# A change to a kernel

A Trainium2 kernel in Tile for eight cores. Each change is traced through the code before it is run; then its result is given, and at the end why.

## The inputs

From the reference program:

~~~python
kernel_name = 'mk_xattn_ffn_d1_seqx_r4_5dd2bf'
~~~

The reference program's inputs, by name, type and shape, before any split over the cores:

~~~text
x: bfloat16 [4, 1024, 256]
ctx_1024: bfloat16 [4, 154, 256]
L0_xattn_Wq: bfloat16 [256, 256]
L0_xattn_bq: bfloat16 [256]
L0_xattn_Wk: bfloat16 [256, 256]
L0_xattn_bk: bfloat16 [256]
L0_xattn_Wv: bfloat16 [256, 256]
L0_xattn_bv: bfloat16 [256]
L0_xattn_Wo: bfloat16 [256, 256]
L0_xattn_bo: bfloat16 [256]
L0_ffn_router_w: bfloat16 [256, 8]
L0_ffn_router_b: bfloat16 [8]
L0_ffn_expert_up: bfloat16 [8, 1024, 256]
L0_ffn_expert_down: bfloat16 [8, 256, 1024]
~~~

## The kernel

This version passes the check below.

~~~python
from concourse import bass, mybir
BF = mybir.dt.bfloat16
F32 = mybir.dt.float32
F16 = mybir.dt.float16
I32 = mybir.dt.int32
U32 = mybir.dt.uint32
ACTF = mybir.ActivationFunctionType
ALU = mybir.AluOpType
AX = mybir.AxisListType
ENG = mybir.EngineType
GROUP = [list(range(8))]
T, D, H, S, E = 512, 256, 16, 154, 8
HT = 256
NS = 512
EPS = 1e-5
CORES = ("core_a", "core_b", "hbm")
def input_shard_spec():
    return {
        "x": (("core_a", "core_b"), "hbm", None),
        "ctx_1024": (("core_a", "core_b"), None, None),
        "L0_ffn_expert_up": (None, CORES, None),
        "L0_ffn_expert_down": (None, None, CORES),
    }
def kernel(tc, ins, outs):
    nc = tc.nc
    out = outs[0]
    V, A, P, G = nc.vector, nc.scalar, nc.tensor, nc.gpsimd
    with tc.sbuf_pool(name="sb", bufs=1) as sb, tc.psum_pool(name="ps", bufs=1) as ps:
        def b1(shape, dt, name):
            return ps.tile(shape, dt, tag="b1", bufs=4, name=name)
        def b2(shape, dt, name):
            return ps.tile(shape, dt, tag="b2", bufs=2, name=name)
        wall = sb.tile([128, 4, 8, 2, 512], BF, name="wall")
        obig = sb.tile([128, 8, 4, D], BF, name="obig")
        with tc.collective(replica_groups=GROUP, shared_outs=[wall[:], obig[:]], sems=7) as cc:
            with tc.manual_schedule(engines={ENG.PE, ENG.Activation, ENG.DVE, ENG.Pool, ENG.SP}):
                body(tc, nc, ins, out, V, A, P, G, sb, b1, b2, wall, obig, cc)
def body(tc, nc, ins, out, V, A, P, G, sb, b1, b2, wall, obig, cc):
    x = sb.tile([128, 4, D], BF, name="x")
    w4 = sb.tile([128, 4, 2, D], BF, name="w4")
    ctx = sb.tile([77, 2, D], BF, name="ctx")
    up = sb.tile([128, 8, D], BF, name="up")
    dn = sb.tile([128, 8, 2, 128], BF, name="dn")
    rows = sb.tile([128, 4, D], BF, name="rows")
    rw = sb.tile([128, 2, E], BF, name="rw")
    rb = sb.tile([128, E], BF, name="rb")
    ident = sb.tile([128, 128], BF, name="ident")
    ones = sb.tile([128, 128], BF, name="ones")
    avg = sb.tile([128, 128], BF, name="avg")
    m8 = sb.tile([128, 8], BF, name="m8")
    m2 = sb.tile([128, 4], BF, name="m2")
    tri = sb.tile([128, 128], BF, name="tri")
    warm = sb.tile([128, 512], BF, name="warm")
    iota = sb.tile([128, NS], F16, name="iota")
    e8 = sb.tile([128, E], F32, name="e8")
    cmin = sb.tile([1, 2, E], F32, name="cmin")
    epst = sb.tile([128, 1], F32, name="epst")
    nhalf = sb.tile([128, 2], F32, name="nhalf")
    econst = sb.tile([128, 1], F32, name="econst")
    cT = sb.tile([128, 2, S], BF, name="cT")
    ct4 = sb.tile([128, 2, 4, 32], BF, name="ct4")
    kT = sb.tile([128, 2, 160], BF, name="kT")
    va = sb.tile([128, H, 17], BF, name="va")
    vt = sb.tile([128, 4, 4, 17], BF, name="vt")
    yes = [sb.tile([128, 2, HT], BF, name="ye%d" % i) for i in range(2)]
    xgs = [sb.tile([128, 2, 768], BF, name="xg%d" % h) for h in range(2)]
    xv = ins["x"][0].rearrange("(n p) d -> p n d", p=128)
    upv = ins["L0_ffn_expert_up"].rearrange("e p d -> p e d")
    dnv = ins["L0_ffn_expert_down"].rearrange("e (p t) f -> p e t f", t=2)
    def load_w(eng, i, nm):
        eng.dma_start(out=w4[:, i], in_=ins["L0_xattn_" + nm].rearrange("(t p) d -> p t d", p=128))
    V.memset(rb[:], 0.0)
    nc.sync.dma_start(out=x[:, 0:2], in_=xv[:, 0:2])
    nc.scalar.dma_start(out=ctx[:], in_=ins["ctx_1024"][0].rearrange("(p t) d -> p t d", t=2))
    load_w(nc.scalar, 0, "Wk")
    load_w(nc.sync, 2, "Wq")
    nc.sync.dma_start(out=up[:, 0:4], in_=upv[:, 0:4])
    nc.sync.dma_start(out=dn[:, 0:4], in_=dnv[:, 0:4])
    load_w(nc.sync, 1, "Wv")
    nc.sync.dma_start(out=x[:, 2:4], in_=xv[:, 2:4])
    nc.sync.dma_start(out=up[:, 4:8], in_=upv[:, 4:8])
    nc.sync.dma_start(out=dn[:, 4:8], in_=dnv[:, 4:8])
    load_w(nc.sync, 3, "Wo")
    nc.sync.dma_start(out=rw[:], in_=ins["L0_ffn_router_w"].rearrange("(t p) e -> p t e", p=128))
    nc.sync.dma_start(out=rb[0:1], in_=ins["L0_ffn_router_b"].rearrange("(o d) -> o d", o=1))
    A.preload_act_table_set("natural_log_exp_and_others")
    V.memset(rows[:], 0.0)
    V.memset(ones[:], 1.0)
    V.memset(avg[:], 1.0 / 128)
    V.memset(warm[:], 0.0)
    V.memset(ident[:], 1.0)
    V.memset(m8[:], 1.0)
    V.memset(m2[:], 1.0)
    V.memset(tri[:], 1.0)
    V.memset(epst[:], EPS)
    V.memset(nhalf[:], -0.5)
    V.memset(econst[:], 2.718281828459045)
    V.memset(cmin[:, 0], 1.0)
    V.memset(cmin[:, 1], 0.0)
    V.memset(kT[:], 0.0)
    V.memset(ct4[:], 0.0)
    V.memset(va[:, :, 16:17], 1.0)
    for i, nm in ((1, "bk"), (0, "bq"), (2, "bv"), (3, "bo")):
        G.dma_start(out=rows[0:1, i], in_=ins["L0_xattn_" + nm].rearrange("(o d) -> o d", o=1))
        if i == 0:
            G.affine_select(out=ident[:], in_=ident[:], compare_op=ALU.is_equal, fill=0.0, base=0,
                            pattern=[[-1, 128]], channel_multiplier=1)
    G.affine_select(out=m8[:], in_=m8[:], compare_op=ALU.is_ge, fill=0.0, base=0,
                    pattern=[[-16, 8]], channel_multiplier=1)
    G.affine_select(out=m8[:], in_=m8[:], compare_op=ALU.is_ge, fill=0.0, base=15,
                    pattern=[[16, 8]], channel_multiplier=-1)
    G.affine_select(out=m2[:], in_=m2[:], compare_op=ALU.is_ge, fill=0.0, base=0,
                    pattern=[[-32, 4]], channel_multiplier=1)
    G.affine_select(out=m2[:], in_=m2[:], compare_op=ALU.is_ge, fill=0.0, base=25,
                    pattern=[[32, 4]], channel_multiplier=-1)
    G.affine_select(out=tri[:], in_=tri[:], compare_op=ALU.is_gt, fill=0.0, base=0,
                    pattern=[[1, 128]], channel_multiplier=-1)
    G.iota(iota[:], pattern=[[1, NS]], base=0, channel_multiplier=0, allow_small_or_imprecise_dtypes=True)
    G.iota(e8[:], pattern=[[1, E]], base=0, channel_multiplier=0, allow_small_or_imprecise_dtypes=True)
    G.tensor_copy(out=vt[:, :, :, 16], in_=m2[:, None, :].to_broadcast([128, 4, 4]))
    def pads():
        for tl in xgs:
            G.memset(tl[:, :, NS:768], 0.0)
        for tl in yes:
            G.memset(tl[:], 0.0)
    wT = sb.tile([128, 4, 2, D], BF, name="wT")
    bcol = sb.tile([128, 4], F32, name="bcol")
    bob = sb.tile([128, 2, 128], BF, name="bob")
    km = sb.tile([128, 2, 8, 128], BF, name="km")
    kt = sb.tile([128, 2, 8, 32], BF, name="kt")
    xT = sb.tile([128, 4, 2, 128], BF, name="xT")
    qT = sb.tile([128, 2, T], BF, name="qT")
    x1 = sb.tile([128, 4, D], F32, name="x1")
    xb = sb.tile([128, 4, D], BF, name="xb")
    lg = sb.tile([128, 4, E], F32, name="lg")
    ob = sb.tile([128, 4, D], BF, name="ob")
    wmine = sb.tile([128, 4, 2, 512], BF, name="wmine")
    hs = [{"ks": (2 * h, 2 * h + 1), "h": h} for h in range(2)]
    def tl(h, shape, dt, nm):
        t_ = sb.tile(shape, dt, name="%s%d" % (nm, h))
        hs[h][nm] = t_
        return t_
    def weight_T(i, copy, ps=b1):
        pt = ps([128, 2, D], BF, "pt")
        for di in range(2):
            for do in range(2):
                P.transpose(pt[:, di, do * 128:(do + 1) * 128], w4[:, i, do, di * 128:(di + 1) * 128], ident[:])
        copy(out=wT[:, i], in_=pt[:])
    def bias_cols(i, dst, copy=V.tensor_copy, wide=None):
        pb = b1([128, 2], F32, "pb")
        for t in range(2):
            P.matmul(pb[:, t:t + 1], lhsT=rows[:, i, t * 128:(t + 1) * 128], rhs=ones[:, 0:1], start=True, stop=True)
        copy(out=dst, in_=pb[:, :, None].to_broadcast([128, 2, wide]) if wide else pb[:])
    def ln_stats(h, src, nm):
        st, mv = tl(h, [128, 2, 6], F32, nm + "st"), tl(h, [128, 2, 2], F32, nm)
        for i, k in enumerate(hs[h]["ks"]):
            V.bn_stats(out=st[:, i], in_=src[:, k])
        for i in range(2):
            V.bn_aggr(out=mv[:, i], in_=st[:, i])
    def rstd1(h):
        rs = tl(h, [128, 2], F32, "rs1")
        if h == 0:
            A.activation(out=rs[:], in_=hs[h]["l1"][:, :, 1], func=ACTF.Ln, bias=epst[:])
            A.activation(out=rs[:], in_=rs[:], func=ACTF.Exp, scale=-0.5)
        else:
            G.tensor_scalar(out=rs[:], in0=hs[h]["l1"][:, :, 1], scalar1=EPS, scalar2=None, op0=ALU.add)
            G.tensor_tensor(out=rs[:], in0=rs[:], in1=nhalf[:], op=ALU.pow)
    def normal(h, eng, src, dst, mv, rs):
        for i, k in enumerate(hs[h]["ks"]):
            eng.tensor_scalar(out=dst[:, k], in0=src[:, k], scalar1=mv[:, i, 0:1], scalar2=rs[:, i:i + 1],
                              op0=ALU.subtract, op1=ALU.mult)
    xn = sb.tile([128, 4, D], BF, name="xn")
    def xn_T(h, copy):
        xnT = tl(h, [128, 2, HT], BF, "xnT")
        pt = b1([128, 2, HT], BF, "pt")
        for i, k in enumerate(hs[h]["ks"]):
            for d in range(2):
                P.transpose(pt[:, d, i * 128:(i + 1) * 128], xn[:, k, d * 128:(d + 1) * 128], ident[:])
        copy(out=xnT[:], in_=pt[:])
    def q_mm(h):
        pq = hs[h]["pq"] = b1([128, 2, HT], F32, "pq")
        for t in range(2):
            for d in range(2):
                P.matmul(pq[:, t], lhsT=wT[:, 2, d, t * 128:(t + 1) * 128], rhs=hs[h]["xnT"][:, d],
                         start=d == 0, stop=d == 1)
    def q_out(h, t, act):
        qs = slice(h * HT, (h + 1) * HT)
        pq = hs[h]["pq"][:, t]
        if act:
            A.activation(out=qT[:, t, qs], in_=pq, func=ACTF.Identity, bias=bcol[:, t:t + 1])
        else:
            V.tensor_scalar(out=qT[:, t, qs], in0=pq, scalar1=bcol[:, t:t + 1], scalar2=None, op0=ALU.add)
    def mask_keys(eng, t, g):
        hsl = slice(4 * g, 4 * g + 4)
        eng.tensor_tensor(out=km[:, t, hsl], in0=kT[:, t, None, 0:128].to_broadcast([128, 4, 128]),
                          in1=m8[:, hsl, None].to_broadcast([128, 4, 128]), op=ALU.mult)
    def mask_tail(eng, t):
        eng.tensor_tensor(out=kt[:, t], in0=kT[:, t, None, 128:160].to_broadcast([128, 8, 32]),
                          in1=m8[:, :, None].to_broadcast([128, 8, 32]), op=ALU.mult)
    def chunk_T(c, copy, ps=b1):
        pt = ps([128, 2, 512], BF, "pt")
        for j in range(2):
            e = 2 * c + j
            for b in range(2):
                P.transpose(pt[:, j, b * 128:(b + 1) * 128], up[:, e, b * 128:(b + 1) * 128], ident[:])
                P.transpose(pt[:, j, 256 + b * 128:384 + b * 128], dn[:, e, b], ident[:])
        copy(out=wmine[:, c], in_=pt[:])
    def chunk_send(c):
        inc = cc.remote_dma_broadcast_einops(
            wall[:, c].rearrange("p r e f -> p r (e f)"), wmine[:, c].rearrange("p e f -> p (e f)"),
            remote_sem=cc.sems[c], repeat="R p f -> S p R f")
        cc.wait_inc(cc.sems[c], inc, acquire=[wall[:, c]])
    def raw_T(h, copy):
        pt = b1([128, 2, 2, 128], BF, "pt")
        for i in range(2):
            for d in range(2):
                P.transpose(pt[:, i, d], x[:, 2 * h + i, d * 128:(d + 1) * 128], ident[:])
        copy(out=xT[:, 2 * h:2 * h + 2], in_=pt[:])
    def values():
        pv = b1([128, 2, D], F32, "pv")
        for i in range(2):
            for d in range(2):
                P.matmul(pv[:, i], lhsT=cT[:, d, 0:128] if i == 0 else ct4[:, d].rearrange("p a b -> p (a b)"),
                         rhs=wT[:, 1, d], start=d == 0, stop=False)
            P.matmul(pv[:, i], lhsT=ones[:], rhs=rows[:, 2], start=False, stop=True)
        V.tensor_copy(out=va[:, :, 0:16], in_=pv[:, 0].rearrange("p (h d) -> p h d", h=H))
        V.tensor_tensor(out=vt[:, :, :, 0:16], in0=pv[:, 1].rearrange("p (g h d) -> p g h d", g=4, h=4),
                        in1=m2[:, None, :, None].to_broadcast([128, 4, 4, 16]), op=ALU.mult)
    def score_pre(h):
        hs[h]["psc"] = b2([128, 4, HT], F32, "psc")
        return hs[h]["psc"][:, 0:2].rearrange("p a b -> p (a b)")
    def score(h, u):
        psc = hs[h].pop("psc", None) or b2([128, 4, HT], F32, "psc")
        for j in range(4):
            if u < 4:
                t = u // 2
                lhsT = km[:, t, (4 * u + j) % 8]
            else:
                t = j // 2
                lhsT = kt[:, t, 4 * (j % 2):4 * (j % 2) + 4].rearrange("p a b -> p (a b)")
            P.matmul(psc[:, j], lhsT=lhsT, rhs=qT[:, t, h * HT:(h + 1) * HT], start=True, stop=True)
        pe = sb.tile([128, 4, HT], BF, tag="pe", bufs=5, name="pe")
        A.activation(out=pe[:], in_=psc[:], func=ACTF.Exp, scale=0.25)
        hs[h]["pe", u] = pe
    def attend(h, u, pavs=None, lhs=None, tiles=(0, 1)):
        if "pav" not in hs[h]:
            hs[h]["pav"] = [b1([128, H, 17], F32, "pav%d" % k) for k in range(2)]
        for k in range(2):
            for j in range(4):
                if u < 4:
                    o, rhs = hs[h]["pav"][k][:, 4 * u + j, :], va[:, 4 * u + j, :]
                else:
                    o, rhs = hs[h]["pav"][k][:, 4 * j:4 * j + 4, :], vt[:, j]
                P.matmul(o, lhsT=hs[h]["pe", u][:, j, k * 128:(k + 1) * 128], rhs=rhs, start=u == 0 and j == 0,
                         stop=(u == 4 and j == 3), skip_group_check=True)
    def norm_sums(h, k):
        if k == 0:
            tl(h, [128, 2, H], F32, "rl")
        V.reciprocal(out=hs[h]["rl"][:, k], in_=hs[h]["pav"][k][:, :, 16])
    def sum_check(h):
        rc, ok = tl(h, [128, 2, H], F32, "rc"), tl(h, [128, 2, H], BF, "ok")
        V.tensor_scalar(out=rc[:], in0=hs[h]["rl"][:], scalar1=1e-20, scalar2=1e20, op0=ALU.max, op1=ALU.min)
        V.tensor_tensor(out=ok[:], in0=rc[:], in1=hs[h]["rl"][:], op=ALU.is_equal)
    def sum_flag(h):
        pf = b1([128, 2 * H], F32, "pf")
        P.matmul(pf[:], lhsT=ones[:], rhs=hs[h]["ok"][:].rearrange("p k h -> p (k h)"), start=True, stop=True)
        fl = tl(h, [1, 1], I32, "fl")
        with nc.allow_low_precision(reason="a count of at most 4096 is exact"):
            V.tensor_reduce(out=fl[:], in_=pf[0:1], axis=AX.X, op=ALU.add)
    def unless_safe(h, gelu):
        good = nc.values_load(hs[h]["fl"][:], engines=[ENG.PE, ENG.Activation, ENG.DVE], min_val=0,
                              max_val=256 * H, skip_runtime_bounds_check_because="a count of at most 4096 rows")
        with tc.If(good < 256 * H):
            if gelu:
                A.preload_act_table_set("natural_log_exp_and_others")
            for i in range(2):
                attend_max(h, i)
                post_pre(h, i)
                post_mm(h, i)
            for i in range(2):
                post_stats(h, i)
            post_aggr(h)
            A.activation(out=hs[h]["rs2"][:], in_=hs[h]["l2"][:, :, 1], func=ACTF.Ln, bias=epst[:])
            A.activation(out=hs[h]["rs2"][:], in_=hs[h]["rs2"][:], func=ACTF.Exp, scale=-0.5)
            post_copy(h, V.tensor_copy)
            if gelu:
                A.preload_act_table_set("gelu_and_others")
    def attend_max(h, i):
        tok = slice((2 * h + i) * 128, (2 * h + i + 1) * 128)
        for c in range(2):
            pm, pt = b2([128, 8, 128], F32, "pm"), b2([128, 8, 32], F32, "pt")
            for g in range(2):
                P.matmul(pm[:, 4 * g:4 * g + 4], lhsT=qT[:, c, tok], rhs=km[:, c, 4 * g:4 * g + 4], start=True,
                         stop=True)
            P.matmul(pt[:], lhsT=qT[:, c, tok], rhs=kt[:, c], start=True, stop=True)
            A.copy(out=sm[:, :, 0:128], in_=pm[:])
            A.copy(out=sm[:, :, 128:S], in_=pt[:, :, 0:26])
            V.tensor_reduce(out=mx[:], in_=sm[:], axis=AX.X, op=ALU.max)
            V.tensor_tensor(out=sm[:], in0=sm[:], in1=mx[:, :, None].to_broadcast([128, 8, S]), op=ALU.subtract)
            V.memset(et[:], 0.0)
            A.activation(out=em[:], in_=sm[:, :, 0:128], func=ACTF.Exp, scale=0.25)
            A.activation(out=et[:, :, 0:26], in_=sm[:, :, 128:S], func=ACTF.Exp, scale=0.25)
            pT = b2([128, 10, 128], BF, "pm")
            for j in range(8):
                P.transpose(pT[:, j], em[:, j], ident[:])
            for j in range(2):
                P.transpose(pT[:, 8 + j], et[:, 4 * j:4 * j + 4].rearrange("p a b -> p (a b)"), ident[:])
            V.tensor_copy(out=eT[:], in_=pT[:])
            pa = b2([128, 8, 17], F32, "pm")
            for j in range(8):
                P.matmul(pa[:, j], lhsT=eT[:, j], rhs=va[:, 8 * c + j], start=j == 0, stop=False, skip_group_check=True)
            for j in range(2):
                P.matmul(pa[:, 4 * j:4 * j + 4], lhsT=eT[:, 8 + j], rhs=vt[:, 2 * c + j], start=False, stop=j == 1,
                         skip_group_check=True)
            V.reciprocal(out=mx[:], in_=pa[:, :, 16])
            V.tensor_tensor(out=hs[h]["ao"][:, i, 8 * c:8 * c + 8], in0=pa[:, :, 0:16],
                            in1=mx[:, :, None].to_broadcast([128, 8, 16]), op=ALU.mult)
        av = hs[h]["ao"][:, i].rearrange("p h d -> p (h d)")
        pT = b2([128, 2, 128], BF, "pm")
        for d in range(2):
            P.transpose(pT[:, d], av[:, d * 128:(d + 1) * 128], ident[:])
        V.tensor_copy(out=hs[h]["aT"][:, i], in_=pT[:])
    sm = sb.tile([128, 8, S], F32, name="sm")
    mx = sb.tile([128, 8], F32, name="mx")
    em = sb.tile([128, 8, 128], BF, name="em")
    et = sb.tile([128, 8, 32], BF, name="et")
    eT = sb.tile([128, 10, 128], BF, name="eT")
    def attn_out(h, k):
        if k == 0:
            tl(h, [128, 2, H, 16], BF, "ao")
        V.tensor_tensor(out=hs[h]["ao"][:, k], in0=hs[h]["pav"][k][:, :, 0:16],
                        in1=hs[h]["rl"][:, k, :, None].to_broadcast([128, H, 16]), op=ALU.mult)
    def attn_T(h, i, copy, ps=b1):
        pt = ps([128, 2, 128], BF, "pt")
        if i == 0:
            tl(h, [128, 2, 2, 128], BF, "aT")
        av = hs[h]["ao"][:, i].rearrange("p h d -> p (h d)")
        for d in range(2):
            P.transpose(pt[:, d], av[:, d * 128:(d + 1) * 128], ident[:])
        copy(out=hs[h]["aT"][:, i], in_=pt[:])
    rw2 = sb.tile([128, 2, 2, E], BF, name="rw2")
    mw2 = sb.tile([128, 3, 2, E], BF, name="mw2")
    rbb = sb.tile([128, E], F32, name="rbb")
    def split(dst, src, shape, nm):
        hi32 = sb.tile(shape, F32, name=nm)
        G.tensor_copy(out=dst[0], in_=src)
        G.tensor_copy(out=hi32[:], in_=dst[0])
        G.tensor_tensor(out=dst[1], in0=src, in1=hi32[:], op=ALU.subtract)
    def router_weights1():
        pr = b1([128, 2, E], F32, "pr")
        for d in range(2):
            P.matmul(pr[:, 0], lhsT=ones[:], rhs=rw[:, d], start=d == 0, stop=d == 1)
        P.matmul(pr[:, 1], lhsT=ones[:], rhs=rb[:], start=True, stop=True)
        rwc = sb.tile([128, 2, E], F32, name="rwc")
        for d in range(2):
            V.scalar_tensor_tensor(out=rwc[:, d], in0=pr[:, 0], scalar=-1.0 / D, in1=rw[:, d],
                                   op0=ALU.mult, op1=ALU.add)
        V.tensor_copy(out=rbb[:], in_=pr[:, 1])
        split((rw2[:, :, 0], rw2[:, :, 1]), rwc[:], [128, 2, E], "rwh")
    def router_weights2():
        pr = b1([128, 3, E], F32, "pr")
        for i in range(2):
            for o in range(2):
                for w in range(2):
                    P.matmul(pr[:, i], lhsT=w4[:, 3, o, i * 128:(i + 1) * 128], rhs=rw2[:, o, w],
                             start=o + w == 0, stop=o + w == 2)
        for o in range(2):
            for w in range(2):
                P.matmul(pr[:, 2], lhsT=bob[:, o], rhs=rw2[:, o, w], start=o + w == 0, stop=o + w == 2)
        mw = sb.tile([128, 3, E], F32, name="mw")
        A.copy(out=mw[:], in_=pr[:])
        split((mw2[:, :, 0], mw2[:, :, 1]), mw[:], [128, 3, E], "mwh")
    def post_pre(h, i):
        if ("po", i) not in hs[h]:
            hs[h]["po", i] = b1([128, D], F32, "po")
        po = hs[h]["po", i]
        P.matmul(po[:], lhsT=ones[:], rhs=rows[:, 3], start=True, stop=False)
        P.matmul(po[:], lhsT=ident[:], rhs=x[:, 2 * h + i], start=False, stop=False)
    def post_mm(h, i):
        po = hs[h]["po", i]
        for d in range(2):
            P.matmul(po[:], lhsT=hs[h]["aT"][:, i, d], rhs=wT[:, 3, d], start=False, stop=d == 1)
    def post_stats(h, i):
        if "l2" not in hs[h]:
            tl(h, [128, 2, 6], F32, "l2st")
            tl(h, [128, 2, 2], F32, "l2")
        V.bn_stats(out=hs[h]["l2st"][:, i], in_=hs[h]["po", i][:])
    def post_aggr(h):
        for i in range(2):
            V.bn_aggr(out=hs[h]["l2"][:, i], in_=hs[h]["l2st"][:, i])
    def post_copy(h, copy):
        for i in range(2):
            copy(out=x1[:, 2 * h + i], in_=hs[h]["po", i][:])
    def post_logits(h):
        pl = hs[h]["pl"] = b1([128, 2, E], F32, "pl")
        for i, k in enumerate(hs[h]["ks"]):
            ops = [(avg[:], mw2[:, 2, w]) for w in range(2)]
            ops += [(xT[:, k, d], rw2[:, d, w]) for d in range(2) for w in range(2)]
            ops += [(hs[h]["aT"][:, i, d], mw2[:, d, w]) for d in range(2) for w in range(2)]
            for n, (l, r) in enumerate(ops):
                P.matmul(pl[:, i], lhsT=l, rhs=r, start=n == 0, stop=n == len(ops) - 1)
    def rstd2(h):
        mv, ve, rs = hs[h]["l2"], tl(h, [128, 2], F32, "ve"), tl(h, [128, 2], F32, "rs2")
        V.tensor_scalar(out=ve[:], in0=mv[:, :, 1], scalar1=EPS, scalar2=None, op0=ALU.add)
        G.tensor_tensor(out=rs[:], in0=ve[:], in1=nhalf[:], op=ALU.pow)
    def normal2(h):
        if h == 0:
            normal(h, G, x1, xb, hs[h]["l2"], hs[h]["rs2"])
            return
        mv, rs, nb = hs[h]["l2"], hs[h]["rs2"], tl(h, [128, 2], F32, "nb")
        V.scalar_tensor_tensor(out=nb[:], in0=mv[:, :, 0], scalar=-1.0, in1=rs[:], op0=ALU.mult, op1=ALU.mult)
        for i, k in enumerate(hs[h]["ks"]):
            A.activation(out=xb[:, k], in_=x1[:, k], func=ACTF.Identity, bias=nb[:, i:i + 1], scale=rs[:, i:i + 1])
    def route(h):
        for i, k in enumerate(hs[h]["ks"]):
            V.scalar_tensor_tensor(out=lg[:, k], in0=hs[h]["pl"][:, i], scalar=hs[h]["rs2"][:, i:i + 1], in1=rbb[:],
                                   op0=ALU.mult, op1=ALU.add)
        srt, idx = tl(h, [128, 2, 8], F32, "srt"), tl(h, [128, 2, 8], U32, "idx")
        for i, k in enumerate(hs[h]["ks"]):
            V.max(out=srt[:, i], in_=lg[:, k])
        for i, k in enumerate(hs[h]["ks"]):
            V.max_index(out=idx[:, i], in_max=srt[:, i], in_values=lg[:, k])
        idf = tl(h, [128, 2, 2], F32, "idf")
        V.tensor_copy(out=idf[:], in_=idx[:, :, 0:2])
        cm = tl(h, [128, 2, 2, 2, E], F32, "cm")
        for w, op in enumerate((ALU.is_equal, ALU.is_gt)):
            V.tensor_tensor(out=cm[:, w], in0=e8[:, None, None, :].to_broadcast([128, 2, 2, E]),
                            in1=idf[:, :, :, None].to_broadcast([128, 2, 2, E]), op=op)
        mk = tl(h, [128, 2, 2, E], BF, "mk")
        V.tensor_tensor(out=mk[:].rearrange("p k w e -> p w k e"), in0=cm[:, :, :, 0], in1=cm[:, :, :, 1], op=ALU.add)
    def route_mm(h):
        mk = hs[h]["mk"]
        pp = hs[h]["pp"] = b1([128, 4, E], F32, "pp")
        P.matmul(pp[:, 2:4], lhsT=ones[:], rhs=mk[:, 0], start=True, stop=False)
        P.matmul(pp[:, 2:4], lhsT=ones[:], rhs=mk[:, 1], start=False, stop=True)
        for k in range(2):
            P.matmul(pp[:, k], lhsT=tri[:], rhs=mk[:, k, 0], start=True, stop=False)
            if k:
                P.matmul(pp[:, k], lhsT=ones[:], rhs=mk[:, 0, 0], start=False, stop=False)
            for k2 in range(2):
                P.matmul(pp[:, k], lhsT=ones[:], rhs=mk[:, k2, 1], start=False, stop=k2 == 1)
    def slots(h):
        pp, cm = hs[h]["pp"], hs[h]["cm"]
        cnt = tl(h, [1, 2, E], I32, "cnt")
        V.tensor_tensor(out=cnt[:], in0=pp[0:1, 2:4], in1=cmin[:], op=ALU.max)
        sp, sl = tl(h, [128, 2, 2, E], F32, "sp"), tl(h, [128, 2, 2], F32, "sl")
        V.tensor_tensor(out=sp[:], in0=cm[:, 0], in1=pp[:, 0:2, None, :].to_broadcast([128, 2, 2, E]), op=ALU.mult)
        V.tensor_reduce(out=sl[:], in_=sp[:], axis=AX.X, op=ALU.add)
    def one_hots(h, b):
        oh = tl(h, [128, 2, 2, 256], BF, "oh%d" % b)
        for k in range(2):
            for j in range(2):
                V.tensor_scalar(out=oh[:, k, j], in0=iota[:, b * 256:(b + 1) * 256],
                                scalar1=hs[h]["sl"][:, k, j:j + 1], scalar2=None, op0=ALU.is_equal)
    def fill(tile_, n):
        for _ in range(n):
            P.matmul(tile_, lhsT=warm[:, 0:128], rhs=warm[:], start=True, stop=True)
    def gather_pre(h, b, nfill=0):
        pg = hs[h]["pg", b] = b1([128, 2, 256], F32, "pg")
        fill(pg[:].rearrange("p a b -> p (a b)"), nfill)
    def gather(h, b, copy):
        pg = hs[h]["pg", b]
        for d in range(2):
            for i, k in enumerate(hs[h]["ks"]):
                for j in range(2):
                    P.matmul(pg[:, d], lhsT=xb[:, k, d * 128:(d + 1) * 128],
                             rhs=hs[h]["oh%d" % b][:, i, j], start=i + j == 0, stop=i + j == 2)
        bs = slice(b * 256, (b + 1) * 256)
        copy(out=xgs[h][:, :, bs], in_=pg[:])
    def choice_exp(h):
        ex, srt = tl(h, [128, 2, 8], F32, "ex"), hs[h]["srt"]
        G.tensor_tensor(out=ex[:], in0=srt[:], in1=srt[:, :, 0:1].to_broadcast([128, 2, 8]), op=ALU.subtract)
        G.tensor_tensor(out=ex[:], in0=econst[:, None, :].to_broadcast([128, 2, 8]), in1=ex[:], op=ALU.pow)
    def choice_weights(h):
        ex, w1, dg = hs[h]["ex"], tl(h, [128, 2], F32, "w1"), tl(h, [128, 2, 128], BF, "dg")
        V.tensor_reduce(out=w1[:], in_=ex[:], axis=AX.X, op=ALU.add)
        V.reciprocal(out=w1[:], in_=w1[:])
        for k in range(2):
            V.tensor_scalar(out=dg[:, k], in0=ident[:], scalar1=ex[:, k, 1:2], scalar2=None, op0=ALU.mult)
        tl(h, [128, 4, HT], BF, "ow")
    def slot_weights(h, b, copy):
        pw = b1([128, 2, HT], F32, "pw")
        for b2_ in range(2):
            bs = slice(b2_ * 128, (b2_ + 1) * 128)
            for k in range(2):
                o = pw[:, b2_, k * 128:(k + 1) * 128]
                P.matmul(o, lhsT=hs[h]["oh%d" % b][:, k, 0, bs], rhs=ident[:], start=True, stop=False)
                P.matmul(o, lhsT=hs[h]["oh%d" % b][:, k, 1, bs], rhs=hs[h]["dg"][:, k], start=False, stop=True)
        copy(out=hs[h]["ow"][:, 2 * b:2 * b + 2], in_=pw[:])
    why = "counts and offsets of at most 512 one-hot slots"
    def load4(h, w, engine, q):
        _, v = nc.values_load_multi_w_load_instructions(
            hs[h]["cnt"][:, w, 4 * q:4 * q + 4], engines=[engine], min_val=1 - w, max_val=HT * (1 + w),
            skip_runtime_bounds_check_because=why)
        return list(v)
    def shapes(h, eng, kind, key, pattern):
        regs = [eng.shape_register(8 * h + e) for e in range(E)]
        for q in range(2):
            n = load4(h, 0, kind, q)
            eng.move_shape(regs[4 * q:4 * q + 4], [[(1, i)] + pattern for i in n])
        hs[h][key] = regs
    def sizes_pe(h):
        shapes(h, P, ENG.PE, "rp", [])
    def sizes_act(h):
        shapes(h, A, ENG.Activation, "ra", [(HT, 4)])
    def sizes_dve(h):
        shapes(h, V, ENG.DVE, "rv", [(HT, 2)])
        hs[h]["offv"] = load4(h, 1, ENG.DVE, 0) + load4(h, 1, ENG.DVE, 1)
        tl(h, [128, 2, 768], BF, "yT")
    def sizes_pool(h):
        hs[h]["offg"] = load4(h, 1, ENG.Pool, 0) + load4(h, 1, ENG.Pool, 1)
    def fetch(h, e):
        if e == 0:
            hs[h]["xe", 0] = xgs[h][:, :, 0:HT]
            return
        xe = sb.tile([128, 2, HT], BF, tag="xe", bufs=4, name="xe")
        G.tensor_copy(out=xe[:], in_=xgs[h][:, :, bass.ds(hs[h]["offg"][e], HT)])
        hs[h]["xe", e] = xe
    def up_(h, e):
        hh = sb.tile([128, 8, HT], BF, tag="hh", bufs=2, name="hh")
        hs[h]["hh", e] = hh
        rp, ra, xe = hs[h]["rp"][e], hs[h]["ra"][e], hs[h]["xe", e]
        for g in range(2):
            ph = b2([128, 4, HT], F32, "ph")
            for r in range(4):
                for d in range(2):
                    P.matmul(ph[:, r].shape_from_register(rp),
                             lhsT=wall[:, e // 2, 4 * g + r, e % 2, d * 128:(d + 1) * 128],
                             rhs=xe[:, d].shape_from_register(rp), start=d == 0, stop=d == 1)
            A.activation(out=hh[:, 4 * g:4 * g + 4].shape_from_register(ra), in_=ph[:].shape_from_register(ra),
                         func=ACTF.Gelu)
    def down_(h, e):
        rp, rv, hh = hs[h]["rp"][e], hs[h]["rv"][e], hs[h]["hh", e]
        py = b1([128, 2, HT], F32, "py")
        for t in range(2):
            for r in range(8):
                P.matmul(py[:, t].shape_from_register(rp),
                         lhsT=wall[:, e // 2, r, e % 2, 256 + t * 128:384 + t * 128],
                         rhs=hh[:, r].shape_from_register(rp), start=r == 0, stop=r == 7)
        ye = yes[e % 2]
        V.tensor_copy(out=ye[:].shape_from_register(rv), in_=py[:].shape_from_register(rv))
        V.tensor_copy(out=hs[h]["yT"][:, :, bass.ds(hs[h]["offv"][e], HT)], in_=ye[:])
    def combine_T(h):
        ys = tl(h, [128, 4, D], BF, "ys")
        yv = ys[:].rearrange("p b (q t) -> p b t q", t=2)
        for g in range(2):
            pt = b1([128, 2, 2, 128], BF, "pt")
            for b in range(2):
                for d in range(2):
                    P.transpose(pt[:, b, d], hs[h]["yT"][:, d, (2 * g + b) * 128:(2 * g + b + 1) * 128], ident[:])
            (V.tensor_copy, A.copy)[g](out=yv[:, 2 * g:2 * g + 2], in_=pt[:])
    def combine_mm(h):
        ys = hs[h]["ys"]
        for i in range(2):
            k = 2 * h + i
            pz = b1([128, D], F32, "pz")
            for b in range(4):
                P.matmul(pz[:], lhsT=hs[h]["ow"][:, b, i * 128:(i + 1) * 128], rhs=ys[:, b], start=b == 0, stop=b == 3)
            V.scalar_tensor_tensor(out=ob[:, k], in0=pz[:], scalar=hs[h]["w1"][:, i:i + 1], in1=x1[:, k],
                                   op0=ALU.mult, op1=ALU.add)
    ov = out.rearrange("b (g k p) d -> p (b g) k d", g=2, p=128)
    def send(ks, sem):
        inc = cc.remote_dma_broadcast_einops(
            obig[:, :, ks].rearrange("p r k d -> p r (k d)"), ob[:, ks].rearrange("p k d -> p (k d)"),
            remote_sem=sem, repeat="R p f -> S p R f")
        cc.wait_inc(sem, inc, acquire=[obig[:, :, ks]])
        for k in range(ks.start, ks.stop):
            nc.sync.dma_start(out=ov[:, :, k], in_=obig[:, :, k])
    wu = b1([128, 512], F32, "wu")
    fill(wu[:], 5)
    ln_stats(0, x, "l1")
    rstd1(0)
    pt = b1([128, 2, 2, 80], BF, "pt")
    for d in range(2):
        for t in range(2):
            P.transpose(pt[:, d, t, 0:77], ctx[:, t, d * 128:(d + 1) * 128], ident[0:77, 0:77])
    V.tensor_copy(out=cT[:].rearrange("p d (t k) -> p d t k", t=2), in_=pt[:, :, :, 0:77])
    G.tensor_copy(out=ct4[:, :, :, 0:26], in_=cT[:, :, None, 128:154].to_broadcast([128, 2, 4, 26]))
    raw_T(0, A.copy)
    weight_T(0, A.copy)
    normal(0, V, x, xn, hs[0]["l1"], hs[0]["rs1"])
    weight_T(2, V.tensor_copy)
    xn_T(0, V.tensor_copy)
    bias_cols(1, bcol[:, 2:4])
    pks = []
    for t in range(2):
        pk = b1([128, S], F32, "pk")
        pks.append(pk)
        for d in range(2):
            P.matmul(pk[:], lhsT=wT[:, 0, d, t * 128:(t + 1) * 128], rhs=cT[:, d], start=d == 0, stop=d == 1)
    V.tensor_scalar(out=kT[:, 0, 0:S], in0=pks[0][:], scalar1=bcol[:, 2:3], scalar2=None, op0=ALU.add)
    A.activation(out=kT[:, 1, 0:S], in_=pks[1][:], func=ACTF.Identity, bias=bcol[:, 3:4])
    bias_cols(0, bcol[:, 0:2])
    q_mm(0)
    mask_keys(V, 0, 0)
    q_out(0, 0, True)
    mask_keys(G, 1, 0)
    mask_keys(V, 0, 1)
    sc = score_pre(0)
    fill(sc, 2)
    score(0, 0)
    q_out(0, 1, False)
    weight_T(1, V.tensor_copy)
    score(0, 1)
    chunk_T(0, V.tensor_copy)
    mask_keys(G, 1, 1)
    mask_tail(G, 1)
    mask_tail(G, 0)
    chunk_send(0)
    ln_stats(1, x, "l1")
    score(0, 2)
    chunk_T(1, V.tensor_copy)
    rstd1(1)
    chunk_send(1)
    pads()
    score(0, 3)
    score(0, 4)
    values()
    router_weights1()
    normal(1, V, x, xn, hs[1]["l1"], hs[1]["rs1"])
    attend(0, 0)
    attend(0, 1)
    attend(0, 2)
    attend(0, 3)
    attend(0, 4)
    weight_T(3, A.copy, b2)
    xn_T(1, A.copy)
    bias_cols(3, bob[:], A.copy, 128)
    for k in range(2):
        norm_sums(0, k)
        attn_out(0, k)
    attn_T(0, 0, V.tensor_copy, b2)
    post_pre(0, 0)
    q_mm(1)
    attn_T(0, 1, V.tensor_copy, b2)
    q_out(1, 0, True)
    q_out(1, 1, True)
    sum_check(0)
    post_mm(0, 0)
    post_stats(0, 0)
    post_pre(0, 1)
    post_mm(0, 1)
    router_weights2()
    sum_flag(0)
    score(1, 0)
    post_stats(0, 1)
    post_aggr(0)
    rstd2(0)
    post_copy(0, A.copy)
    unless_safe(0, False)
    normal2(0)
    post_logits(0)
    score(1, 1)
    chunk_T(2, A.copy)
    chunk_send(2)
    attend(1, 0)
    score(1, 2)
    route(0)
    route_mm(0)
    attend(1, 1)
    score(1, 3)
    slots(0)
    sizes_pe(0)
    sizes_act(0)
    sizes_pool(0)
    one_hots(0, 0)
    score(1, 4)
    A.preload_act_table_set("gelu_and_others")
    attend(1, 2)
    gather_pre(0, 0)
    gather(0, 0, V.tensor_copy)
    one_hots(0, 1)
    attend(1, 3)
    gather_pre(0, 1)
    gather(0, 1, V.tensor_copy)
    attend(1, 4)
    chunk_T(3, A.copy)
    chunk_send(3)
    sizes_dve(0)
    for k in range(2):
        norm_sums(1, k)
        attn_out(1, k)
    sum_check(1)
    for e in range(4):
        fetch(0, e)
    order = [(0, e) for e in range(8)] + [(1, e) for e in range(8)]
    def after(n):
        if n == 0:
            sum_flag(1)
            attn_T(1, 0, A.copy)
            attn_T(1, 1, A.copy)
            fetch(0, 4)
            raw_T(1, A.copy)
            for i in range(2):
                post_pre(1, i)
                post_mm(1, i)
                post_stats(1, i)
            post_aggr(1)
            rstd2(1)
            post_copy(1, V.tensor_copy)
            unless_safe(1, True)
        if n == 1:
            post_logits(1)
            fetch(0, 5)
        if n == 2:
            fetch(0, 6)
            fetch(0, 7)
            route(1)
        if n == 3:
            normal2(1)
            route_mm(1)
            slots(1)
            one_hots(1, 0)
            one_hots(1, 1)
            choice_exp(0)
        if n == 5:
            gather_pre(1, 0)
            gather(1, 0, A.copy)
            gather_pre(1, 1)
            gather(1, 1, V.tensor_copy)
        if n == 6:
            sizes_pe(1)
            sizes_act(1)
            sizes_pool(1)
            sizes_dve(1)
            for e in range(4):
                fetch(1, e)
            choice_weights(0)
        if n == 7:
            choice_exp(1)
        if n == 8:
            slot_weights(0, 0, V.tensor_copy)
            slot_weights(0, 1, A.copy)
            fetch(1, 4)
        if n == 9:
            combine_T(0)
            fetch(1, 5)
        if n == 10:
            combine_mm(0)
            send(slice(0, 2), cc.sems[4])
            fetch(1, 6)
            choice_weights(1)
        if n == 11:
            slot_weights(1, 0, V.tensor_copy)
            fetch(1, 7)
        if n == 12:
            slot_weights(1, 1, V.tensor_copy)
    for n in range(len(order) + 1):
        if n < len(order):
            up_(*order[n])
        if n:
            down_(*order[n - 1])
        after(n)
    combine_T(1)
    combine_mm(1)
    send(slice(2, 3), cc.sems[5])
    send(slice(3, 4), cc.sems[6])
~~~

## The check

Each version is built for the chip and then run in the instruction-level simulator with its race detector on. The run must end, and the outputs must be finite and agree with the reference within bounds. A version can fail by a data race, a semaphore race, a deadlock, NaN or inf, wrong values, a read of memory that it has not written, or a refusal by the build. The simulator fills memory that was never written with NaN and refuses most reads of bytes that still belong to an earlier tile. Tile gives a tile its slot at its first write; tiles of one tag take their slots in the order in which the code first writes them, while other ready work may be reordered; a deadlock over slots is found when the kernel is built.

## Change 1, to the kernel above

~~~diff
--- before.py
+++ after.py
@@ -204,7 +204,11 @@
             for b in range(2):
                 P.transpose(pt[:, j, b * 128:(b + 1) * 128], up[:, e, b * 128:(b + 1) * 128], ident[:])
                 P.transpose(pt[:, j, 256 + b * 128:384 + b * 128], dn[:, e, b], ident[:])
-        copy(out=wmine[:, c], in_=pt[:])
+        hs[0]["chunk"] = pt
+        if copy:
+            chunk_out(c, copy)
+    def chunk_out(c, copy):
+        copy(out=wmine[:, c], in_=hs[0]["chunk"][:])
     def chunk_send(c):
         inc = cc.remote_dma_broadcast_einops(
             wall[:, c].rearrange("p r e f -> p r (e f)"), wmine[:, c].rearrange("p e f -> p (e f)"),
@@ -229,7 +233,7 @@
     def score_pre(h):
         hs[h]["psc"] = b2([128, 4, HT], F32, "psc")
         return hs[h]["psc"][:, 0:2].rearrange("p a b -> p (a b)")
-    def score(h, u):
+    def score(h, u, now=True):
         psc = hs[h].pop("psc", None) or b2([128, 4, HT], F32, "psc")
         for j in range(4):
             if u < 4:
@@ -239,6 +243,11 @@
                 t = j // 2
                 lhsT = kt[:, t, 4 * (j % 2):4 * (j % 2) + 4].rearrange("p a b -> p (a b)")
             P.matmul(psc[:, j], lhsT=lhsT, rhs=qT[:, t, h * HT:(h + 1) * HT], start=True, stop=True)
+        hs[h]["psc", u] = psc
+        if now:
+            score_exp(h, u)
+    def score_exp(h, u):
+        psc = hs[h]["psc", u]
         pe = sb.tile([128, 4, HT], BF, tag="pe", bufs=5, name="pe")
         A.activation(out=pe[:], in_=psc[:], func=ACTF.Exp, scale=0.25)
         hs[h]["pe", u] = pe
@@ -270,7 +279,7 @@
     def unless_safe(h, gelu):
         good = nc.values_load(hs[h]["fl"][:], engines=[ENG.PE, ENG.Activation, ENG.DVE], min_val=0,
                               max_val=256 * H, skip_runtime_bounds_check_because="a count of at most 4096 rows")
-        with tc.If(good < 256 * H):
+        with tc.If(good < 256 * H, preferred_fallthrough_block=False):
             if gelu:
                 A.preload_act_table_set("natural_log_exp_and_others")
             for i in range(2):
@@ -288,7 +297,7 @@
     def attend_max(h, i):
         tok = slice((2 * h + i) * 128, (2 * h + i + 1) * 128)
         for c in range(2):
-            pm, pt = b2([128, 8, 128], F32, "pm"), b2([128, 8, 32], F32, "pt")
+            pm, pt = b2([128, 8, 128], F32, "pm"), b1([128, 8, 32], F32, "pt")
             for g in range(2):
                 P.matmul(pm[:, 4 * g:4 * g + 4], lhsT=qT[:, c, tok], rhs=km[:, c, 4 * g:4 * g + 4], start=True,
                          stop=True)
@@ -609,23 +618,23 @@
     chunk_send(0)
     ln_stats(1, x, "l1")
     score(0, 2)
+    values()
+    rstd1(1)
+    score(0, 3)
+    score(0, 4)
+    router_weights1()
+    bias_cols(3, bob[:], A.copy, 128)
     chunk_T(1, V.tensor_copy)
-    rstd1(1)
     chunk_send(1)
     pads()
-    score(0, 3)
-    score(0, 4)
-    values()
-    router_weights1()
     normal(1, V, x, xn, hs[1]["l1"], hs[1]["rs1"])
     attend(0, 0)
     attend(0, 1)
     attend(0, 2)
     attend(0, 3)
+    weight_T(3, A.copy, b2)
     attend(0, 4)
-    weight_T(3, A.copy, b2)
     xn_T(1, A.copy)
-    bias_cols(3, bob[:], A.copy, 128)
     for k in range(2):
         norm_sums(0, k)
         attn_out(0, k)
@@ -636,89 +645,93 @@
     q_out(1, 0, True)
     q_out(1, 1, True)
     sum_check(0)
+    router_weights2()
     post_mm(0, 0)
     post_stats(0, 0)
     post_pre(0, 1)
     post_mm(0, 1)
-    router_weights2()
     sum_flag(0)
-    score(1, 0)
+    post_copy(0, A.copy)
+    score(1, 0, False)
     post_stats(0, 1)
     post_aggr(0)
     rstd2(0)
-    post_copy(0, A.copy)
     unless_safe(0, False)
+    score_exp(1, 0)
     normal2(0)
     post_logits(0)
     score(1, 1)
-    chunk_T(2, A.copy)
-    chunk_send(2)
     attend(1, 0)
     score(1, 2)
+    chunk_T(2, None)
     route(0)
-    route_mm(0)
+    chunk_out(2, V.tensor_copy)
+    chunk_send(2)
     attend(1, 1)
     score(1, 3)
+    route_mm(0)
     slots(0)
-    sizes_pe(0)
+    one_hots(0, 0)
+    attend(1, 2)
+    score(1, 4)
+    A.preload_act_table_set("gelu_and_others")
+    attend(1, 3)
     sizes_act(0)
     sizes_pool(0)
-    one_hots(0, 0)
-    score(1, 4)
-    A.preload_act_table_set("gelu_and_others")
-    attend(1, 2)
     gather_pre(0, 0)
     gather(0, 0, V.tensor_copy)
     one_hots(0, 1)
-    attend(1, 3)
+    sizes_pe(0)
     gather_pre(0, 1)
     gather(0, 1, V.tensor_copy)
     attend(1, 4)
-    chunk_T(3, A.copy)
-    chunk_send(3)
-    sizes_dve(0)
+    for e in range(4):
+        fetch(0, e)
     for k in range(2):
         norm_sums(1, k)
         attn_out(1, k)
     sum_check(1)
-    for e in range(4):
-        fetch(0, e)
+    sizes_dve(0)
+    chunk_T(3, A.copy)
+    chunk_send(3)
     order = [(0, e) for e in range(8)] + [(1, e) for e in range(8)]
     def after(n):
         if n == 0:
+            raw_T(1, A.copy)
+            fetch(0, 4)
+        if n == 1:
             sum_flag(1)
-            attn_T(1, 0, A.copy)
+            attn_T(1, 0, V.tensor_copy)
             attn_T(1, 1, A.copy)
-            fetch(0, 4)
-            raw_T(1, A.copy)
             for i in range(2):
                 post_pre(1, i)
+            fetch(0, 5)
+        if n == 2:
+            for i in range(2):
                 post_mm(1, i)
                 post_stats(1, i)
             post_aggr(1)
             rstd2(1)
             post_copy(1, V.tensor_copy)
+            fetch(0, 6)
+        if n == 3:
             unless_safe(1, True)
-        if n == 1:
             post_logits(1)
-            fetch(0, 5)
-        if n == 2:
-            fetch(0, 6)
             fetch(0, 7)
             route(1)
-        if n == 3:
+        if n == 4:
             normal2(1)
             route_mm(1)
             slots(1)
             one_hots(1, 0)
             one_hots(1, 1)
             choice_exp(0)
-        if n == 5:
+        if n == 6:
             gather_pre(1, 0)
             gather(1, 0, A.copy)
             gather_pre(1, 1)
             gather(1, 1, V.tensor_copy)
-        if n == 6:
+        if n == 7:
             sizes_pe(1)
             sizes_act(1)
             sizes_pool(1)
@@ -726,7 +739,7 @@
             for e in range(4):
                 fetch(1, e)
             choice_weights(0)
-        if n == 7:
+        if n == 8:
             choice_exp(1)
         if n == 8:
             slot_weights(0, 0, V.tensor_copy)
~~~

### Trace

1. The hunks in order:
 - `chunk_T` stores its PSUM tile in `hs[0]["chunk"]`, and `chunk_out` does the copy to `wmine[:, c]`; tag b1.
 - `score` gains `now`, and `score_exp` allocates `pe` and runs the Exp; tag b2, key `("psc", u)`.
 - `tc.If` gets `preferred_fallthrough_block=False`.
 - `attend_max` takes its `pt` `[128, 8, 32]` F32 (1 KiB) from b1 instead of b2.
 - Main sequence: `values`, `router_weights1` and `bias_cols(3)` move before `chunk_T(1)`; `weight_T(3)` moves before `attend(0, 4)`; `router_weights2` moves before `post_mm(0, 0)`; `post_copy(0)` moves before `score(1, 0, False)`.
 - The sizes, gathers, fetches, and chunks 2 and 3 move.
 - `after(n)`: half 1's work is spread over n = 0 to 8.

2. PSUM space. b1 is 4 slots of one bank and b2 is 2 slots of 4 KiB, so 8 banks are full. The moved `pt` is 1 KiB in a 2 KiB slot, so no growth. The question is only whether a tile's first write ever needs a slot whose last reader is later in the code.

3. The names. Can `("psc", u)` collide with `hs[h].pop("psc", None)`? One key is a tuple and the other a string; `score_pre(0)` still hands its tile to `score(0, 0)`. `chunk_T(2, None)` is followed by `chunk_out(2, V.tensor_copy)` before any other `chunk_T`, so the stored tile is chunk 2's. `wmine[:, 2]` is written before `chunk_send(2)`. Closed.

4. First part, b1. `values()` reads `wT[:, 1]` (written by `weight_T(1)`), `cT`, `ct4`, `m2` and `rows[:, 2]`, all written earlier. Its `pv` is evacuated by a V copy and a V multiply. `router_weights1` and `bias_cols(3)` each evacuate at once, and `bob` is then ready for `router_weights2`. `chunk_T(1)` evacuates at once. `attend(0, 0)` opens `pav0` and `pav1`; two are live. `weight_T(3, A.copy, b2)` finds b2 free after Exp(0,4), and writes banks other than the open `pav` groups, so no `first_mm` clears their bits. `xn_T(1)` is a third b1 tile. `xn` for half 1 was normalised earlier, after `rstd1(1)`.

5. Middle part, b1. After `attn_out(0, 1)` both `pav` tiles are done. `post_pre(0, 0)` takes `po0`, `q_mm(1)` takes `pq`, done by the two `q_out` calls. `router_weights2` needs `rw2` (the split in `router_weights1`), `w4[:, 3]` and `bob`; all written. Its `pr` is copied to `mw` by A. Then `po1` and `pf`: three live at most. `post_copy(0, A.copy)` follows `post_mm(0, 1)`, so it reads complete sums. Does A reading `po1` collide with V's `bn_stats` on the same bank? The Trainium skill's PSUM page makes even read with read a collision, but Tile orders any same-bank pair of two engines on a tile. Closed.

6. The held score tile. `score(1, 0, False)` writes a b2 slot, and its reader `score_exp(1, 0)` comes after the If. Can the If block starve? Inside, `pm` takes the other b2 slot, read only by `A.copy(out=sm[:, :, 0:128], in_=pm[:])`. Next `pT` (2560 B, read by `V.tensor_copy(out=eT[:], ...)`), then `pa` (544 B, last read by the multiply into `ao`), then `pT` of `[128, 2, 128]`. Each is finished before the next begins, through c = 0, 1 and i = 0, 1. One slot is enough. With the old `b2` for `pt`, `pm` and `pt` would both have been live beside the held tile; the move to b1 removes that. In b1: `po0`, `po1` and `pt` are three of four, `pf` having been read by the reduce before the load. No deadlock here.

7. Tables in the If. `rs2`, `l2` and `aT` exist before both calls. For half 0, natural_log_exp is still active since the gelu preload comes after `score(1, 4)`. For half 1, the block loads natural_log_exp and restores gelu. `score_exp(1, 0)` therefore runs Exp with its own set.

8. Half 1's scores. `post_logits(0)` opens `pl`; `attend(1, 0)` opens `pav0` and `pav1`; `chunk_T(2, None)` opens the fourth b1 tile. `po0` and `po1` ended in the If, so exactly four are live. `route(0)` then reads `pl`, with no new b1 tile until `route_mm(0)`, by which time `pl` and the chunk are both free: `pav0`, `pav1`, `pp`. The two gathers add one each after `slots(0)` is done. The `pe` tag has 5 slots; (1,0) to (1,4) follow all of half 0's attends. Tight, but it fits.

9. Registers and fetches. `sizes_act(0)`, `sizes_pool(0)`, `sizes_pe(0)` and `sizes_dve(0)` all follow `slots(0)`, which writes `cnt`. `fetch(0, 0..3)` follow `sizes_pool(0)` and both gathers. The xe tag has 4 slots: 1, 2, 3, then 4 at n = 0. `fetch(0, 5)` at n = 1 follows `up_(0, 1)`; 6 at n = 2 follows `up_(0, 2)`; 7 at n = 3 follows `up_(0, 3)`. Half 1's 1 to 3 come at n = 7, after `up_(0, 7)`; 4 at n = 8; 5 at n = 9 after `up_(1, 1)`; 7 at n = 11 after `up_(1, 3)`. No fetch waits on a later use.

10. The loop's b1. n = 1: `py` ends, `pf` and two `attn_T` tiles end, `po0` and `po1` open. n = 2: `py` is third; `post_mm` completes the open groups in their own banks. n = 3: `py` done, the If uses `pt` as third, then `pl` and `route(1)`. n = 4: `pp`. n = 6: the two `pg`. `up_`'s `ph` tiles have been read by Gelu before the If at n = 3, so b2 is free there. `x1`, `xT[2:4]` (n = 0) and `aT` (n = 1) precede `post_logits(1)`.

11. Half 1 before n = 8: `xgs[1]` at n = 6, its shape registers and `yT` at n = 7, so `up_(1, 0)` and `down_(1, 0)` find them. `choice_exp(0)` at 4 precedes `choice_weights(0)` at 7, then `slot_weights(0)` at 8; `choice_exp(1)` at 8 precedes `choice_weights(1)` at 10. Offsets of half 0 are last used at n = 8 and have their own registers.

12. Collectives: every core issues chunks 0 to 3 in one order, each on its own `cc.sems[c]`, outside the Ifs. `wall[:, c]` is acquired before `up_` reads it.

13. Forecast: no fault was found. The riskiest access is the `psc` tile of `score(1, 0, False)` held across the If; the b1 `pt` and the serial use of one b2 slot close it. What the printed lines leave open is the handling of the new `tc.If` keyword. A pass is expected.

Verdict before the run: it passes the check (chance of passing: 84 in 100).

### Result

The version deadlocked.

~~~text
concourse.bass_interp.DeadlockException: Deadlock detected!
Tile pm_524 (needed by I-523, BassTileConditionalBlock from kernel.py::282) is waiting for a slot of tag 'b2' of pool 'ps' (bufs=2); only 1 of that tag's slots is held (by psc_506), but this control-flow block can't start until as many are free as its body uses.
If the tiles on a line above must be live at the same time, raise bufs= for their tag or give some of them another tag.
Core 0, ins I-697, InstActivation from kernel.py::252 deadlocked waiting for instruction I-523, BassTileConditionalBlock from kernel.py::282 to start in instruction I-697
Core 0, ins I-698, InstTensorScalarPtr from kernel.py::170 deadlocked waiting for instruction I-694, InstTensorCopy from kernel.py::402 to complete in instruction I-698
Core 0, ins I-698, InstTensorScalarPtr from kernel.py::170 deadlocked waiting for instruction I-693, InstActivation from kernel.py::293 to complete in instruction I-698
Core 0, ins I-698, InstTensorScalarPtr from kernel.py::170 deadlocked waiting for instruction I-690, InstBNStatsAggregate from kernel.py::399 to complete in instruction I-698
Core 0, ins I-699, InstTensorScalarPtr from kernel.py::170 deadlocked waiting for instruction I-691, InstBNStatsAggregate from kernel.py::399 to complete in instruction I-699
Core 0, ins I-699, InstTensorScalarPtr from kernel.py::170 deadlocked waiting for instruction I-695, InstTensorCopy from kernel.py::402 to complete in instruction I-699
Core 0, ins I-699, InstTensorScalarPtr from kernel.py::170 deadlocked waiting for instruction I-693, InstActivation from kernel.py::293 to complete in instruction I-699
Core 0, ins I-699, InstTensorScalarPtr from kernel.py::170 deadlocked waiting for instruction I-698, InstTensorScalarPtr from kernel.py::170 to start in instruction I-699
Core 0, ins I-701, InstMatmult from kernel.py::410 deadlocked waiting for instruction I-523, BassTileConditionalBlock from kernel.py::282 to start in instruction I-701
[cut]
~~~

## Trying a fix

The message says that block I-523, the If of unless_safe, needs more free b2 slots than the one left while psc_506 holds the other; a block starts only when it can have its slots together. I-697, on the Exp line kernel.py::252, waits for I-523 to start, so each waits for the other. attend_max takes pm, pT, pa and a last pT from b2; PE can also issue the next c's pm before DVE has read pa, so its tiles need not stay in one slot. Holding the score past the If set this off. A repair must release psc first. Moving its Exp before the If does that; splitting the body's tags would still depend on the block's slot count. The second If has no held b2 score. The message is cut.

~~~diff
--- before.py
+++ after.py
@@ -657,6 +657,6 @@
     post_aggr(0)
     rstd2(0)
+    score_exp(1, 0)
     unless_safe(0, False)
-    score_exp(1, 0)
     normal2(0)
     post_logits(0)
~~~

With the Exp in front, psc_506 has its last reader before the block, and both b2 slots can become free. The pe tag has 5 slots and half 0's five are already consumed, so (1, 0) fits. The remaining risk is b1: po0 and po1 leave two slots for the block's pt tiles. One pt is live at a time, but the block's own count may be larger, and this fault could have hidden that. A pass is likelier than not. Chance of passing: 80 in 100.

The patched version passed the check.

The run confirms that `psc` read before the block cures the deadlock; the patched version was not run on a chip. It gives up keeping that score tile across the If; the split of `score` stays. "A repair must release psc first" is false: `attend_max` is another place to mend, since by the message's rule a body that needs no more b2 slots than the one left free could start while `psc` holds the other. The b1 move of `pt` was not tested alone.

## Why change 1 failed

The deciding rule comes from the message: a control-flow block "can't start until as many are free as its body uses". The slots of a tag are thus asked for together, at the start of the block, and not only as each tile inside is first written.

Before the change, `score(1, 0)` issued its Exp ahead of `unless_safe(0, False)`, so no b2 tile had a reader left behind the block, and `pm` and `pt` could both come from b2.

On a chip. The build stops while the instructions are being ordered, so no program exists and nothing reaches a chip.

The trace in hindsight. Step 6 reached the right place and asked the right question, "Can the If block starve?", then answered "One slot is enough". It assumed that slots inside the block are only asked for tile by tile, as in straight-line code. Its sentence "Each is finished before the next begins" is not assured by the data either: the next c's `pm` reads only `qT` and `km`, so with a second slot PE can write it before DVE has read `pa`. The printed code showed the risk: `score(1, 0, False)`, then `unless_safe(0, False)`, then `score_exp(1, 0)`, with two b2 slots and several b2 tiles in `attend_max`. The message prints no count for the body; that one free slot of two was not enough shows that it is charged both.

Step 6 was right that the old b2 `pt` would have been live beside `pm`; moving it alone removed too little. Its b1 tiles, `po0`, `po1` and `pt`, gave no fault in the patched version, which keeps `pt` in b1. Step 13 named the `psc` tile as the riskiest access, yet closed it on the same assumption and left only the keyword open; the patched version passes with that keyword in place. Step 2 had already narrowed the search too far: it said that the question is only whether a tile's first write needs a slot whose last reader is later, and so left out that a block asks for the slots its body uses together, at its start.

To carry over. When a change leaves a pool tile to be read after a `tc.If` block that does not use it, compare the slots that such tiles leave of the tag with all the slots its body uses, since the block starts only when it can have them together; serial reuse inside it is no proof.
